# A change to a kernel

A Trainium2 kernel in Tile. Each change is traced through the code before it is run; then its result is given, and at the end why.

## The inputs

From the reference program:

~~~python
kernel_name = 'mk_sandwich_d2_jaxref_r4_e142e5'
~~~

The reference program's inputs, by name, type and shape:

~~~text
L0_attn_x: float32 [4, 1024, 256]
L0_attn_Wq: float32 [256, 256]
L0_attn_Wk: float32 [256, 256]
L0_attn_Wv: float32 [256, 256]
L0_attn_proj: float32 [256, 64]
L0_ffn_gate_w: float32 [8, 256]
L0_ffn_w_gate: float32 [8, 256, 352]
L0_ffn_w_up: float32 [8, 256, 352]
L0_ffn_w_down: float32 [8, 352, 256]
L0_ffn_sw_gate: float32 [256, 704]
L0_ffn_sw_up: float32 [256, 704]
L0_ffn_sw_down: float32 [704, 256]
L1_attn_Wq: float32 [256, 1024]
L1_attn_Wk: float32 [256, 1024]
L1_attn_Wv: float32 [256, 1024]
L1_attn_Wo: float32 [1024, 256]
L1_ffn_ln1_g: float32 [256]
L1_ffn_ln1_b: float32 [256]
L1_ffn_Wqkv: float32 [256, 768]
L1_ffn_Wproj: float32 [256, 256]
L1_ffn_ln2_g: float32 [256]
L1_ffn_ln2_b: float32 [256]
L1_ffn_Wgate: float32 [256, 8]
L1_ffn_W1: float32 [8, 256, 1024]
L1_ffn_b1: float32 [8, 1024]
L1_ffn_W2: float32 [8, 1024, 256]
L1_ffn_b2: float32 [8, 256]
~~~

## The kernel

This version passes the check below. Parts that the changes do not touch are left out, as marked.

~~~python
import math
from contextlib import ExitStack
import concourse.bass as bass
import concourse.tile as tile
from concourse import mybir
from concourse._compat import with_exitstack
from concourse.masks import make_causal_mask, make_identity, make_upper_triangular
F32 = mybir.dt.float32
BF16 = mybir.dt.bfloat16
I32 = mybir.dt.int32
AF = mybir.ActivationFunctionType
ALU = mybir.AluOpType
ENGINES = {mybir.EngineType.PE, mybir.EngineType.DVE, mybir.EngineType.Activation}
AX = mybir.AxisListType
PSUM = bass.MemoryType.PSUM
DRAM = bass.MemoryType.DRAM
P = 128
D = 256
NC = D // P
B = 4
L = 1024
TPB = L // P
# ... lines 23 to 29 left out
H3, HD3 = 16, 64
# ... lines 31 to 35 left out
MASK = -(2.0**100)
def chunks(width):
    return [(i, min(P, width - i * P)) for i in range((width + P - 1) // P)]
class Ctx:
    def __init__(self, ctx, tc):
        self.tc, self.nc = tc, tc.nc
        nc = tc.nc
        self.const = ctx.enter_context(tc.tile_pool(name="const", bufs=1))
        self.small = ctx.enter_context(tc.tile_pool(name="small", bufs=3))
        self.turn = 0
        self.ident = self.const.tile([P, P], F32, name="ident")
        make_identity(nc, self.ident)
        self.mask = self.const.tile([P, P], F32, name="causal")
        make_causal_mask(nc, self.mask, MASK)
        self.ident16 = self.const.tile([P, P], BF16, name="ident16")
        nc.vector.tensor_copy(self.ident16, self.ident)
        self.mask16 = self.const.tile([P, P], BF16, name="causal16")
        nc.vector.tensor_copy(self.mask16, self.mask)
        self.mhalf = self.const.tile([P, TPB], F32, name="mhalf")
        nc.gpsimd.memset(self.mhalf, -0.5)
        self.rev = self.const.tile([P, TPB, E], F32, name="rev")
        for e in range(E):
            nc.gpsimd.memset(self.rev[:, :, e : e + 1], float(E - e))
    def open_psum(self, ctx, name, banks=0):
        self.banks = banks
        self.psum = ctx.enter_context(self.tc.tile_pool(name=name, bufs=2, space=PSUM, reuse_waits="tile"))
    def big(self, name):
        return self.psum.tile([P, 1024], F32, tag="big", name=name)
    def bank(self, name):
        return self.psum.tile([P, 512], F32, tag="bank", name=name, bufs=self.banks)
    def tr(self, name):
        if self.banks:
            return self.bank(name)
        return self.psum.tile([P, 512], F32, tag="tr", name=name)
    def acc(self, name):
        if self.banks:
            return self.bank(name)
        return self.psum.tile([P, 512], F32, tag="acc", name=name)
    def copy(self, out, in_):
        self.turn ^= 1
        if self.turn:
            self.nc.vector.tensor_copy(out, in_)
        else:
            self.nc.scalar.copy(out, in_)
    def stats(self, rows, kept=""):
        nc, n = self.nc, len(rows)
        st = self.small.tile([P, TPB, 6], F32, tag="st", name="st")
        bufs = 8 if kept else 3
        mv = self.small.tile([P, TPB, 2], F32, tag="mv" + kept, name="mv", bufs=bufs)
        ve = self.small.tile([P, TPB], F32, tag="ve", name="ve")
        rstd = self.small.tile([P, TPB], F32, tag="rstd" + kept, name="rstd", bufs=bufs)
# ... lines 87 to 97 left out
    def add_normalised(self, x, rows, pool):
        nc, n = self.nc, len(rows)
        mv, rstd = self.stats(rows)
        shift = self.small.tile([P, TPB], F32, tag="shift", name="shift")
# ... lines 102 to 110 left out
    def transposed(self, out, rows, affine=None):
        nc = self.nc
        for c in range(NC):
            for j in range(0, len(rows), 4):
                n = min(4, len(rows) - j)
                ps = self.tr("ps_t")
                for k in range(n):
                    nc.tensor.transpose(
                        ps[:, k * P : (k + 1) * P],
                        rows[j + k][:, c * P : (c + 1) * P],
                        self.ident,
                    )
                to = out[:, c, j * P : (j + n) * P]
                if affine is None:
                    self.copy(to, ps[:, : n * P])
# ... lines 126 to 141 left out
    def router(self, ps):
        lg = self.small.tile([P, TPB, E], F32, tag="lg", name="lg")
        self.nc.vector.tensor_copy(lg.rearrange("p a e -> p (a e)"), ps[:, : TPB * E])
        return self.softmax(lg)
    def softmax(self, lg):
        nc, small = self.nc, self.small
        m = small.tile([P, TPB], F32, tag="lgm", name="lgm")
        nc.vector.tensor_reduce(m, lg, AX.X, ALU.max)
        nc.vector.tensor_tensor(lg, lg, self.wide(m), ALU.subtract)
        sc = small.tile([P, TPB, E], F32, tag="sc", name="sc")
        nc.scalar.activation(sc, lg, AF.Exp)
        s = small.tile([P, TPB], F32, tag="lgs", name="lgs")
        nc.vector.tensor_reduce(s, sc, AX.X, ALU.add)
        nc.vector.reciprocal(s, s)
        nc.vector.tensor_tensor(sc, sc, self.wide(s), ALU.mult)
        return sc
    @staticmethod
    def wide(a):
        return a.unsqueeze(2).to_broadcast([P, TPB, E])
    def top(self, sc):
        nc, small = self.nc, self.small
        m = small.tile([P, TPB], F32, tag="topm", name="topm")
        nc.vector.tensor_reduce(m, sc, AX.X, ALU.max)
        eq = small.tile([P, TPB, E], F32, tag="topeq", name="topeq")
        nc.vector.tensor_tensor(eq, sc, self.wide(m), ALU.is_equal)
        nc.vector.tensor_tensor(eq, eq, self.rev, ALU.mult)
        r = small.tile([P, TPB], F32, tag="topr", name="topr")
        nc.vector.tensor_reduce(r, eq, AX.X, ALU.max)
        oh = small.tile([P, TPB, E], F32, tag="oh", name="oh", bufs=6)
        nc.vector.tensor_tensor(oh, self.rev, self.wide(r), ALU.is_equal)
        return oh
    def top2(self, sc):
        first = self.top(sc)
        rest = self.small.tile([P, TPB, E], F32, tag="rest", name="rest")
# ... lines 176 to 185 left out
class LinearAttention:
    def __init__(self, k, pool, Wq, Wk, WvT, proj):
        nc = k.nc
        self.k, self.pool = k, pool
        wq = per_chunk(nc, pool, Wq, "l0_wq", tag="xn", bufs=2)
        wk = per_chunk(nc, pool, Wk, "l0_wk", tag="xn", bufs=2)
        pr = per_chunk(nc, pool, proj, "l0_proj")
        self.wvT = per_chunk(nc, pool, WvT, "l0_wvT")
        self.m = []
        for w, name in ((wq, "l0_mq"), (wk, "l0_mk")):
            m = pool.tile([P, NC, PF], F32, name=name)
            ps = k.acc("ps_m")
            for c in range(NC):
                for ec in range(NC):
                    nc.tensor.matmul(
                        ps[:, c * PF : (c + 1) * PF],
                        w[:, ec, c * P : (c + 1) * P],
                        pr[:, ec, :],
                        start=(ec == 0),
                        stop=(ec == NC - 1),
                    )
            k.copy(m.rearrange("p c f -> p (c f)"), ps[:, : NC * PF])
            self.m.append(m)
# ... lines 209 to 215 left out
    def batch(self, x, b):
# ... lines 217 to 226 left out
        ps = k.big("ps_q")
# ... lines 228 to 235 left out
        ps = k.acc("ps_k")
# ... lines 237 to 244 left out
        ps = k.acc("ps_kx")
# ... lines 246 to 253 left out
        k.copy(kxT.rearrange("p c f -> p (c f)"), ps[:, : NC * PF])
        kv = pool.tile([PF, D + 1], F32, tag="kv", name="kv", bufs=2)
        nc.gpsimd.memset(kv[:, D : D + 1], 1.0)
        ps = k.acc("ps_kv")
# ... lines 258 to 262 left out
        k.copy(kv[:, :D], ps[:PF, :D])
        y = xn
        for j in range(TPB):
# ... lines 266 to 269 left out
            z = k.small.tile([P, 1], F32, tag="z", name="z")
            nc.vector.tensor_scalar(z, ps[:, D : D + 1], 1e-8, None, ALU.add)
            nc.vector.reciprocal(z, z)
            nc.scalar.activation(y[:, j, :], ps[:, :D], AF.Copy, scale=z)
        k.add_normalised(rows, [y[:, j, :] for j in range(TPB)], pool)
class SwigluMoe:
    GROUP = 4
    WIDE = 2 * P
# ... lines 278 to 281 left out
    def __init__(self, k, ctx, gateT, w_gate, w_up, w_down, sw_gate, sw_up, sw_down):
# ... lines 283 to 287 left out
        dram = ctx.enter_context(tc.tile_pool(name="moe_slots", bufs=1, space=DRAM))
        self.rows_in = dram.tile([NT * P + 1, D], F32, name="moe_in")
        self.slots_out = dram.tile([self.BLOCKS * self.WIDE, D], F32, name="moe_out")
# ... lines 291 to 316 left out
        self.part = numbers("part", [1], [[0, 1]], mult=1)
        self.column = numbers("column", [P], [[1, P]])
        self.token = numbers("token", [NT], [[P, NT]], base=-n, mult=1)
        self.before = pool.tile([P, E, E], F32, name="moe_before")
# ... lines 321 to 338 left out
    def route(self, x, b):
        k, nc, pool = self.k, self.k.nc, self.pool
        at = slice(b * TPB, (b + 1) * TPB)
# ... lines 342 to 355 left out
        ps = k.tr("ps_logits")
# ... lines 357 to 359 left out
        mask = k.small.tile([P, TPB, E], F32, tag="mask", name="mask", bufs=2)
        nc.vector.tensor_tensor(mask, first, second, ALU.add)
        comb = k.small.tile([P, TPB, E], F32, tag="comb", name="comb", bufs=2)
        nc.vector.tensor_tensor(comb, mask, sc, ALU.mult)
        s = k.small.tile([P, TPB], F32, tag="combs", name="combs")
        nc.vector.tensor_reduce(s, comb, AX.X, ALU.add)
        nc.vector.tensor_scalar(s, s, 1e-20, None, ALU.add)
        nc.vector.reciprocal(s, s)
        nc.vector.tensor_tensor(comb, comb, k.wide(s), ALU.mult)
        nc.vector.tensor_scalar(comb, comb, ROUTE_SCALE, None, ALU.mult)
        m2 = mask.rearrange("p a e -> p (a e)")
        ps = k.tr("ps_count")
# ... lines 372 to 374 left out
        before = k.small.tile([P, TPB, E], F32, tag="before", name="before", bufs=2)
# ... lines 376 to 384 left out
        count = k.small.tile([P, TPB, E], F32, tag="count", name="count", bufs=2)
# ... lines 386 to 389 left out
        t = k.small.tile([P, TPB, E], F32, tag="pick", name="pick", bufs=2)
        for i, oh in enumerate((first, second)):
            nc.gpsimd.tensor_copy(self.hot[:, at, i, :], oh)
            for out, values in ((self.rank, count), (self.weight, comb)):
                nc.vector.tensor_tensor(t, values, oh, ALU.mult)
                nc.vector.tensor_reduce(out[:, at, i], t, AX.X, ALU.add)
    def place(self):
# ... lines 397 to 408 left out
        def rows(a, m):
            return a.unsqueeze(1).to_broadcast([P, m, a.shape[1]])
        over = tt(
            new(E, n), self.seen.unsqueeze(2).to_broadcast([P, E, n]), self.full, ALU.is_gt
# ... lines 413 to 417 left out
        for i, out in enumerate(self.rows):
            each, at = (F2, (i - 1) * P) if i else (P, 0)
            row = new(nb)
            nc.vector.tensor_scalar(row, expert, float(each), float(at), ALU.mult, ALU.add)
            nc.vector.tensor_scalar(out, row, self.part, None, ALU.add)
# ... lines 423 to 427 left out
        slot = summed(tt(new(2 * NT, E), hot, rows(first, 2 * NT), ALU.mult))
# ... lines 429 to 437 left out
        ps = k.acc("ps_src")
# ... lines 439 to 448 left out
    def swiglu(self, xT, cols, wg, wu):
# ... lines 450 to 452 left out
        for f, n in chunks(F2):
            ps = k.big("ps_gu")
            for half, w in ((0, wg), (1, wu)):
                for c in range(NC):
                    nc.tensor.matmul(
                        ps[:n, half * 512 : half * 512 + W],
# ... lines 459 to 468 left out
        ps = k.acc("ps_y")
# ... lines 470 to 477 left out
    def always(self, b):
        k, nc = self.k, self.k.nc
        for g0 in range(0, TPB, self.GROUP):
            for h, (wg, wu, wd) in enumerate(self.shared):
                hT = self.swiglu(self.xT[b], slice(g0 * P, (g0 + self.GROUP) * P), wg, wu)
                for t0 in range(0, self.GROUP, 2):
# ... lines 484 to 486 left out
                    if h == 0:
                        k.copy(y, ps)
# ... lines 489 to 506 left out
    def chosen(self, j):
        k, nc, pool = self.k, self.k.nc, self.work
        at = slice(j * self.WIDE, (j + 1) * self.WIDE)
        wg, wu, wd = self.got.pop(j)
# ... lines 511 to 518 left out
        xT = self.pool.tile([P, NC, L], F32, tag="moe_xT", name="moe_xTb", bufs=self.KEPT)
        ps = k.tr("ps_xin")
        for c in range(NC):
            for t in range(2):
                nc.tensor.transpose(
                    ps[:, (2 * c + t) * P : (2 * c + t + 1) * P],
                    xin[:, t, c * P : (c + 1) * P], k.ident,
                )
        k.copy(xT[:, :, : self.WIDE], ps.rearrange("p (c t) -> p c t", c=NC))
        hT = self.swiglu(xT, slice(0, self.WIDE), wg, wu)
        ps = self.down(hT, 0, wd)
        y = pool.tile([P, 2, D], F32, tag="moe_yb", name="moe_yb", bufs=2)
        k.copy(y.rearrange("p t d -> p (t d)"), ps)
        nc.scalar.dma_start(self.slots_out[at, :].rearrange("(s p) d -> p s d", p=P), y)
    def combine(self, x, b):
        k, nc, pool = self.k, self.k.nc, self.work
        for n0 in range(b * TPB, (b + 1) * TPB, self.GROUP):
            tiles = range(n0, n0 + self.GROUP)
            got = self.pool.tile([P, TPB, D], F32, tag="moe_xn", name="moe_got", bufs=2)
            for n in tiles:
                for i in range(2):
                    t = got[:, 2 * (n - n0) + i, :]
                    nc.gpsimd.indirect_dma_start(
                        out=t, out_offset=None, in_=self.slots_out,
                        in_offset=bass.IndirectOffsetOnAxis(ap=self.dest[:, n, i : i + 1], axis=0),
                    )
                    y = self.y[:, n, :]
                    nc.vector.scalar_tensor_tensor(
                        y, t, self.weight[:, n, i : i + 1], y, ALU.mult, ALU.add
                    )
            k.add_normalised([x[:, n, :] for n in tiles], [self.y[:, n, :] for n in tiles], pool)
    def run(self, x):
        with self.k.tc.tile_pool(name="moe_work", bufs=1, reuse_waits="tile") as pool:
            self.work, self.got = pool, {}
            self.route(x, B - 1)
            self.place()
            self.always(B - 2)
            for j in range(self.BLOCKS):
                self.chosen(j)
                if j + self.AHEAD < self.BLOCKS:
                    self.fetch(j + self.AHEAD)
            self.always(B - 1)
            for b in range(B):
                self.combine(x, b)
# ... lines 563 to 569 stand in the diff
        self.wk = per_chunk(nc, pool, Wk, "l1_wk")
        self.wv = per_chunk(nc, pool, Wv, "l1_wv")
        self.wo = pool.tile([P, self.NP, D], F32, name="l1_wo")
        nc.sync.dma_start(self.wo, Wo.rearrange("(c p) n -> p c n", p=P))
        self.wide_mask = pool.tile([P, 512], F32, name="l1_mask")
        nc.vector.memset(self.wide_mask, 0.0)
        nc.vector.tensor_copy(self.wide_mask[:, 512 - P :], k.mask)
# ... lines 577 to 582 stand in the diff
        with self.k.tc.manual_schedule(engines=ENGINES):
            for j in range(TPB):
                self.measure(x, 0, j)
            for j in range(TPB):
                self.norm(x, 0, j)
                self.flip(0, j)
            for w in range(3):
                self.project(0, 0, w)
            self.scores(steps[0])
            for n, step in enumerate(steps):
# ... lines 593 to 599 stand in the diff
                        self.measure(x, b + 1, at)
                    if 0 <= at - 5 < TPB:
                        self.norm(x, b + 1, at - 5)
                    if 0 <= at - 7 < TPB:
                        self.flip(b + 1, at - 7)
                after = n // TPB + 1
# ... lines 606 to 619 stand in the diff
                    self.finish(B - 1, j)
                if j >= 2:
                    self.add(x, B - 1, j - 2, kept)
    def measure(self, x, b, j):
        if j == 0:
            self.xn[b] = self.pool.tile([P, TPB, D], F32, tag="xn", name="xn3", bufs=2)
            self.xT[b] = self.pool.tile([P, NC, L], F32, tag="xT", name="xT3", bufs=2)
        self.st[b, j] = self.k.stats([x[:, b * TPB + j, :]], "3")
    def norm(self, x, b, j):
        row = x[:, b * TPB + j, :]
        self.k.normalise(self.xn[b][:, j, :], row, self.st.pop((b, j)), 0)
    def flip(self, b, j):
        k, nc = self.k, self.k.nc
        ps = k.bank("ps_t")
        for c in range(NC):
            nc.tensor.transpose(
                ps[:, c * P : (c + 1) * P], self.xn[b][:, j, c * P : (c + 1) * P], k.ident
            )
        k.copy(
            self.xT[b][:, :, j * P : (j + 1) * P],
            ps[:, : NC * P].rearrange("p (c t) -> p c t", c=NC),
        )
    def project(self, b, hp, which):
        k, nc, pool, xT = self.k, self.k.nc, self.pool, self.xT[b]
        if which == 2:
            t = pool.tile([P, TPB, 2, HD3], F32, tag="v", name="v", bufs=2)
            for h in range(0, TPB, 4):
                ps = k.bank("ps_v")
                for j in range(4):
                    for c in range(NC):
                        nc.tensor.matmul(
                            ps[:, j * P : (j + 1) * P], xT[:, c, (h + j) * P : (h + j + 1) * P],
                            self.wv[:, c, hp * P : (hp + 1) * P],
                            start=(c == 0), stop=(c == NC - 1),
                        )
                k.copy(t[:, h : h + 4].rearrange("p j a d -> p (j a d)"), ps)
            self.v[b, hp] = t
            return
        w, name = ((self.wq, "qT"), (self.wk, "kT"))[which]
        t = pool.tile([P, L], F32, tag=name, name=name, bufs=2)
        for h in range(0, L, 512):
            ps = k.bank("ps_qk")
            for c in range(NC):
                nc.tensor.matmul(
                    ps, w[:, c, hp * P : (hp + 1) * P], xT[:, c, h : h + 512],
                    start=(c == 0), stop=(c == NC - 1),
                )
            if which == 0:
                nc.scalar.activation(t[:, h : h + 512], ps, AF.Copy, scale=1.0 / math.sqrt(HD3))
            else:
                nc.vector.tensor_copy(t[:, h : h + 512], ps)
        self.qk[b, hp] = (*self.qk.get((b, hp), ()), t)
    def scores(self, step):
        k, nc, pool = self.k, self.k.nc, self.pool
        b, hp, i = step
        qT, kT = self.qk[b, hp]
        n = (i + 1) * P
        parts, nms = [], []
# ... lines 678 to 684 stand in the diff
                    ps[a][:, :w], qT[rows, i * P : (i + 1) * P], kT[rows, c : c + w],
                    start=True, stop=True,
                )
            nm = k.small.tile([P, 2], F32, tag="nm3", name="nm", bufs=6)
# ... lines 689 to 706 stand in the diff
            )
        sums = self.sums[b, hp, i // self.G]
        es = [pool.tile([P, L], F32, tag="e", name="e", bufs=4)[:, :n] for _ in range(2)]
        for c, w, ps, sign in parts:
            for a in range(2):
                nc.scalar.activation(
                    es[a][:, c : c + w], ps[a][:, :w], AF.Exp, bias=nm[:, a : a + 1], scale=sign,
                    accum_out=sums[:, i % self.G, a, c // 512 : c // 512 + 1],
                )
# ... lines 716 to 752 stand in the diff
        del self.e[step]
        eT, v = self.eT.pop(step), self.v[b, hp]
        if i % self.G == 0:
            self.o = k.psum.tile([P, 512], F32, tag="o", name="ps_o", bufs=1)
        at = i % self.G * P
        for t in range(i + 1):
            for a in range(2):
                nc.tensor.matmul(
                    self.o[a * HD3 : (a + 1) * HD3, at : at + P], v[:, t, a, :],
                    eT[a * (i + 1) + t],
                    start=(t == 0), stop=(t == i),
                )
        if i % self.G == self.G - 1:
            part = b, i // self.G
            if hp == 0:
# ... lines 768 to 774 stand in the diff
        at = j % self.G * P
        for hp in range(self.NP):
            nc.tensor.matmul(
                ps[:, :D], self.oT[b, j // self.G][:, hp, at : at + P], self.wo[:, hp, :],
                start=(hp == 0), stop=(hp == self.NP - 1),
            )
        row = self.xn[b][:, j, :]
        nc.vector.tensor_tensor(row, ps[:, :D], row, ALU.add)
        self.added[b, j] = k.stats([row], "3")
    def add(self, x, b, j, kept):
        k, nc, n = self.k, self.k.nc, b * TPB + j
        t = self.pool.tile([P, D], F32, tag="lnout", name="lnout", bufs=3)
        k.normalise(t, self.xn[b][:, j, :], self.added.pop((b, j)), 0)
        nc.gpsimd.tensor_tensor(x[:, n, :], x[:, n, :], t, ALU.add)
        if j % 2:
            nc.sync.dma_start(kept[:, n - 1 : n + 1, :], x[:, n - 1 : n + 1, :])
class RopeBlock:
    SLOT = 32
    PER = P // SLOT
    NG = H4 // PER
    VW = HD4 + 1
    LEAD = 12
    BUSY = {mybir.EngineType.PE, mybir.EngineType.DVE, mybir.EngineType.Activation,
            mybir.EngineType.Pool}
    def __init__(self, k, ctx, keep, w):
        nc, tc = k.nc, k.tc
        self.k = k
        self.keep = keep
        self.affine1 = self.pair_of(w["ln1_g"], w["ln1_b"], "ln1")
        self.affine2 = self.pair_of(w["ln2_g"], w["ln2_b"], "ln2")
        self.wgate = per_chunk(nc, keep, w["Wgate"], "wgate")
        self.dest = keep.tile([P, NT, 2], I32, name="dest")
        self.gates = keep.tile([P, NT, 2], F32, name="gates")
        self.src = keep.tile([P, SLOTS // P], I32, name="src")
        dram = ctx.enter_context(tc.tile_pool(name="slots", bufs=1, space=DRAM))
        self.rows_in = dram.tile([NT * P + 1, D], F32, name="rows_in")
        self.slots_out = dram.tile([ROWS, D], F32, name="slots_out")
        pool = self.pool = ctx.enter_context(tc.tile_pool(name="rope", bufs=1, reuse_waits="tile"))
        self.psum = ctx.enter_context(tc.tile_pool(name="psum4", bufs=1, space=PSUM, reuse_waits="tile"))
        self.wqkv = per_chunk(nc, pool, w["Wqkv"], "wqkv")
        self.wproj = per_chunk(nc, pool, w["Wproj"], "wproj")
        self.cos = pool.tile([P, TPB, 4, HD4 // 2], F32, name="cos")
        self.sin = pool.tile([P, TPB, 4, HD4 // 2], F32, name="sin")
        nc.sync.dma_start(self.cos, w["cos"])
# ... lines 819 to 853 left out
        nc.sync.dma_start(
            self.rows_in[NT * P :, :].rearrange("p (h d) -> p h d", d=P),
            zero[:1].unsqueeze(1).to_broadcast([1, NC, P]),
        )
        nc.sync.dma_start(
            self.slots_out[:P, :].rearrange("p (h d) -> p h d", d=P),
            zero.unsqueeze(1).to_broadcast([P, NC, P]),
        )
        nc.gpsimd.memset(self.kpad[:, :, HD4 : HD4 + 1], 1.0)
        self.values = []
        for j in range(2):
            v = pool.tile([P, TPB, H4 * self.VW + self.SLOT - self.VW], F32, name=f"v4_{j}")
            nc.gpsimd.memset(v, 1.0)
            self.values.append(v)
        self.kT, self.qT, self.norm, self.nms, self.os = {}, {}, {}, {}, {}
# ... lines 869 to 876 left out
    def pair_of(self, g, b, name):
        out = []
        for src, s in ((g, "g"), (b, "b")):
            t = self.keep.tile([P, NC], F32, name=f"{name}_{s}")
            with self.k.nc.allow_non_contiguous_dma(reason="a vector over partitions"):
# ... lines 882 to 884 left out
    def bank(self, tag):
        if tag == "misc":
            self.turns += 1
            tag = self.spare[self.turns % len(self.spare)]
        bufs = {"main": 4, "exp": 3, "sums": 1}[tag]
        return self.psum.tile([P, 512], F32, tag=tag, name=f"ps_{tag}", bufs=bufs)
    def new(self, shape, name, bufs):
        return self.pool.tile([P, *shape], F32, tag=name, name=name, bufs=bufs)
    def run(self, x):
        self.x = x
        blocks = [(b, h) for b in range(B) for h in range(TPB // 4)]
        groups = [(b, h, g) for b, h in blocks for g in range(self.NG)]
        sets_a = [(*bhg, *s) for bhg in groups for s in self.maxima_of(*bhg[1:])]
        sets_b = [(*bhg, t) for bhg in groups for t in self.keys_of(bhg[1])]
        steps = []
        for n in range(len(sets_b) + self.LEAD):
            a = n if n < len(sets_a) else None
            q = n - self.LEAD if n >= self.LEAD else None
            steps += [(a, q, None)] if a is None or q is None else [(a, q, 0), (a, q, 1)]
        at_a, at_b = {}, {}
        for n, (a, q, _) in enumerate(steps):
            at_a[a] = at_b[q] = n
        self.queue(blocks, groups, sets_a, sets_b, at_a, at_b)
        with self.k.tc.manual_schedule(engines=self.BUSY):
# ... lines 909 to 912 left out
            for n, (a, q, half) in enumerate(steps):
                alone = half is None
                parts_a, parts_b = [], []
                if a is not None:
# ... lines 917 to 919 left out
                    heads = range(self.PER) if alone else (2 * half, 2 * half + 1)
                    parts_a = [self.open_a(s, r, "exp" if alone and r > 1 else "main")
                               for r in heads]
                if q is not None:
                    s = sets_b[q]
                    if half != 1:
                        self.must(("query", *s[:3]))
                        et = self.new([self.PER, 512], "et", 3)
                    heads = range(self.PER) if alone else (2 - 2 * half, 3 - 2 * half)
                    parts_b = [self.open_b(s, r, "main" if alone and r > 1 else "exp")
                               for r in heads]
                    if half != 1 and len(behind) > 1:
                        self.values_b(*behind.pop(0))
                    for r, ps in parts_b:
                        self.exp_b(s, et, r, ps)
                    if half != 0:
# ... lines 936 to 939 left out
                self.between(n, half)
# ... lines 941 to 944 left out
    class Task:
        def __init__(self, name, due, fn, bank, after, soonest):
            self.name, self.due, self.fn, self.bank = name, due, fn, bank
            self.after, self.soonest = after, soonest
    def queue(self, blocks, groups, sets_a, sets_b, at_a, at_b):
# ... lines 950 to 954 left out
        sums = {}
        for n, s in enumerate(sets_b):
            sums[s[:3]] = at_b.get(n + 2, at_b[len(sets_b) - 1] + 1)
        end = {bh: sums[(*bh, self.NG - 1)] for bh in blocks}
        def add(name, due, fn, *args, bank=True, after=(), soonest=-10**6):
            self.tasks[name] = self.Task(name, due, lambda: fn(*args), bank, after, soonest)
        def ago(name, order, n, back):
            return [(name, *order[n - back])] if n >= back else []
        tiles = [(b, 4 * h + j) for b, h in blocks for j in range(4)]
        pairs = [(b, i // 2) for b, i in tiles[::2]]
        free = [0, 0]
        for n, (b, i) in enumerate(tiles):
# ... lines 967 to 969 left out
            if n >= 4:
                apart = (begin - first[(*blocks[n // 4 - 1], 0)]) / 4
            d = begin - 1 - (3 - j) * max(6, min(12, apart))
            if j == 0:
                if n >= 12:
                    free[0] = end[blocks[n // 4 - 3]] + 1
                if n >= 16:
                    free[1] = end[blocks[n // 4 - 4][0], TPB // 4 - 1] + 1
                add(("stats", b, h), d - 28, self.stats_of, b, h, bank=False,
                    after=ago("rows", tiles, n, 5))
            add(("rows", b, i), d - 16, self.rows_of, b, i, bank=False,
# ... lines 981 to 987 left out
            add(("rotate", b, i), d - 7, self.rotate, b, i, bank=False,
                after=[("qkv1", b, i), *ago("pads", tiles, n, 1)])
            add(("pads", b, i), d - 5, self.pads, b, i, bank=False,
# ... lines 991 to 995 left out
        for n, bhg in enumerate(groups):
            s = last[bhg]
            add(("nms", *bhg), s + 1, self.gather, *bhg, bank=False,
                after=ago("query", groups, n, 1), soonest=s)
            add(("query", *bhg), s + 2, self.augment, *bhg, after=[("nms", *bhg)], soonest=s + 1)
            s = sums[bhg]
            add(("of", *bhg), s + 4, self.sums_of, *bhg, soonest=s + 2,
                after=ago("oT", pairs, n // 4 * 2 + 1, 2))
        for n, (b, u) in enumerate(pairs):
            h, j = divmod(u, 2)
            s = end[b, h] + 5 + 2 * j
            add(("oT", b, u), s + 1, self.turn_out, b, u,
                after=[("of", b, h, g) for g in range(self.NG)] + ago("proj", pairs, n, 2),
                soonest=s)
            add(("proj", b, u), s + 4, self.project, b, u, after=[("oT", b, u)], soonest=s + 2)
            for i in (2 * u, 2 * u + 1):
                add(("stats2", b, i), s + 6 + i % 2, self.stats2_of, b, i, bank=False,
                    after=[("proj", b, u)], soonest=s + 4)
            if j == 1:
                add(("rstd2", b, h), s + 8, self.rstd2_of, b, h, bank=False,
                    after=[("stats2", b, 4 * h + v) for v in range(4)], soonest=s + 5)
            s = end[b, h] + 15 + 4 * j
            for i in (2 * u, 2 * u + 1):
                sent = ago("t2T", pairs, n, 2)
                add(("t2", b, i), s + 2 + i % 2, self.t2_of, b, i, bank=False,
# ... lines 1021 to 1026 left out
        for b in range(B):
# ... lines 1028 to 1030 left out
            for n, (name, part, bank) in enumerate(self.routing(b)):
                name = ("route", b, *name)
                add(name, e + 2 * n + 2, part, bank=bank, after=before, soonest=e + 2 * n)
# ... lines 1034 to 1043 left out
    def drain(self, which):
        for t in sorted(self.tasks.values(), key=lambda t: t.due):
            if which(t) and t.name in self.tasks:
                self.one(t)
    def between(self, n, half):
        ways = [(False, 24), (True, -2)] if half == 0 else [(False, 24), (True, 24), (True, 8)]
        for bank, ahead in ways:
            can = [
                t for t in self.tasks.values()
                if t.bank == bank and t.soonest <= n and t.due <= n + ahead
# ... lines 1054 to 1062 left out
    def open_a(self, s, r, tag):
        b, h, g, i, c, w = s
        ps = self.bank(tag)
# ... lines 1066 to 1071 left out
    def max_a(self, s, r, ps):
        b, h, g, i, c, w = s
        nc = self.k.nc
        if (b, h, g) not in self.nms:
            self.nms[b, h, g] = self.new([h + 1, 4, self.PER], f"nm4{h}", 2)
        out, own = self.nms[b, h, g][:, c // 512, i % 4, r : r + 1], ps[:, :w]
        if c + w == (i + 1) * P:
            nc.vector.tensor_tensor_reduce(
                out=own, in0=own, in1=self.wide_mask[:, 512 - w :], scale=-1.0,
                scalar=-MASK, op0=ALU.add, op1=ALU.min, accum_out=out,
# ... lines 1082 to 1084 left out
    def gather(self, b, h, g):
        nc = self.k.nc
        nm = self.nms.pop((b, h, g))
        own = self.mpad.rearrange("p (i r) d -> p i r d", i=4)[:, :, :, HD4]
        if h == 0:
            nc.vector.tensor_copy(own, nm[:, 0])
        else:
            nc.vector.tensor_tensor(own, nm[:, 0], nm[:, 1], ALU.min)
    def augment(self, b, h, g):
        nc = self.k.nc
        pt = self.bank("misc")
        for j in range(4):
            nc.tensor.transpose(
                pt[:, j * P : (j + 1) * P],
                self.mpad[:, j * self.PER : (j + 1) * self.PER, :].rearrange("p r d -> p (r d)"),
                self.k.ident,
            )
        q = self.qT[b, h][:, g, :]
        nc.vector.tensor_tensor(q, q, pt, ALU.add)
# ... lines 1104 to 1106 left out
    def open_b(self, s, r, tag):
# ... lines 1108 to 1110 left out
        ps = self.bank(tag)[:, : 512 - off]
# ... lines 1112 to 1127 left out
    def values_b(self, s, et):
# ... lines 1129 to 1131 left out
        if t == first:
            self.sums = self.bank("sums")
        for r in range(self.PER):
            at = r * self.SLOT
            v0 = (g * self.PER + r) * self.VW
            self.k.nc.tensor.matmul(
                self.sums[at : at + self.SLOT, off:],
                self.values[b % 2][:, t, v0 : v0 + self.SLOT], et[:, r, off:],
                start=(t == first), stop=(t == last),
            )
        if t == last:
            o = self.os[b, h, g] = self.new([512], "os", 3)
            self.k.nc.scalar.copy(o, self.sums)
    def stats_of(self, b, h):
# ... lines 1146 to 1155 left out
        half = self.k.mhalf[:, :4]
        tt(t, var, self.eps, ALU.add)
        tt(r1, t, half, ALU.pow)
# ... lines 1159 to 1161 left out
        tt(r2, t, half, ALU.pow)
# ... lines 1163 to 1182 left out
    def turn_to(self, rows):
        ps = self.bank("misc")
        for c in range(NC):
            for j, row in enumerate(rows):
                to = (2 * c + j) * P
                self.k.nc.tensor.transpose(
                    ps[:, to : to + P], row[:, c * P : (c + 1) * P], self.k.ident
                )
        return ps
    def turn_rows(self, b, u):
        ps = self.turn_to([self.hs.pop((b, i)) for i in (2 * u, 2 * u + 1)])
        hT = self.hTs[b, u] = self.new([NC, 2 * P], "hT4", 2)
        self.affine_to(hT, ps, self.affine1)
    def qkv(self, b, i, a):
        nc = self.k.nc
        half = 3 * D // 2
# ... lines 1199 to 1202 left out
        ps = self.bank("misc")
        for c in range(NC):
            nc.tensor.matmul(
                ps[:, :half], hT[:, c, :], self.wqkv[:, c, a * half : (a + 1) * half],
                start=(c == 0), stop=(c == NC - 1),
            )
        nc.scalar.copy(to, ps[:, :half])
    def rotate(self, b, i):
        nc = self.k.nc
        qkv = self.rows.pop((b, i))
# ... lines 1213 to 1217 left out
        for s in range(2):
            nc.gpsimd.tensor_tensor(
                tb[:, :, :, s, :], qk[:, :, :, 1 - s, :],
                sin[:, :, s, :].unsqueeze(1).to_broadcast([P, H4, 2, h2]),
                ALU.mult,
            )
        nc.vector.tensor_tensor(
            ta, qkv[:, :, : 2 * HD4],
            self.cos[:, i].rearrange("p a d -> p (a d)").unsqueeze(1).to_broadcast([P, H4, 2 * HD4]),
            ALU.mult,
        )
        v = self.values[b % 2][:, i, : H4 * self.VW].rearrange("p (h d) -> p h d", h=H4)
        nc.gpsimd.tensor_copy(v[:, :, :HD4], qkv[:, :, 2 * HD4 :])
        self.turned[b, i] = ta, tb
    def pads(self, b, i):
        ta, tb = self.turned.pop((b, i))
# ... lines 1234 to 1238 left out
    def to_slots(self, b, i, a):
# ... lines 1240 to 1244 left out
        pt = self.bank("misc")
        for g in range(self.NG):
            nc.tensor.transpose(
                pt[:, g * P : (g + 1) * P],
                pad[:, g * self.PER : (g + 1) * self.PER, :].rearrange("p h d -> p (h d)"),
                self.k.ident,
            )
        out = to[key][:, :, i % 4 * P : (i % 4 + 1) * P]
        pt = pt.rearrange("p (g t) -> p g t", g=self.NG)
        nc.scalar.copy(out, pt)
    def sums_of(self, b, h, g):
        nc = self.k.nc
        ps = self.bank("misc")
        o = self.os.pop((b, h, g))
        for j in range(4):
            nc.tensor.transpose(
                ps[:, j * P : (j + 1) * P], o[:, j * P : (j + 1) * P], self.k.ident
# ... lines 1262 to 1264 left out
        nc.vector.reciprocal(r, o4[:, :, :, HD4])
        if g == 0:
            self.outs[b, h] = self.new([4, self.NG, self.PER, HD4], "o4", 1)
        nc.vector.tensor_tensor(
            self.outs[b, h][:, :, g], o4[:, :, :, :HD4],
            r.unsqueeze(3).to_broadcast([P, 4, self.PER, HD4]), ALU.mult,
        )
    def turn_out(self, b, u):
        o = self.outs[b, u // 2]
        ps = self.turn_to(
            [o[:, i].rearrange("p g r d -> p (g r d)") for i in (u % 2 * 2, u % 2 * 2 + 1)]
        )
        oT = self.oTs[b, u] = self.new([NC, 2, P], "oT4", 2)
        self.k.nc.scalar.copy(oT.rearrange("p c j t -> p (c j t)"), ps)
    def project(self, b, u):
        oT = self.oTs.pop((b, u))
        pp = self.bank("misc")
        for j in range(2):
            for c in range(NC):
                self.k.nc.tensor.matmul(
                    pp[:, j * D : (j + 1) * D], oT[:, c, j, :], self.wproj[:, c, :],
# ... lines 1286 to 1297 left out
    def rstd2_of(self, b, h):
        tt = self.k.nc.gpsimd.tensor_tensor
        mv = self.mv2.pop((b, h))
# ... lines 1301 to 1317 left out
        ps = self.turn_to([self.t2[b, i] for i in (2 * u, 2 * u + 1)])
        t = self.t2T[b, u] = self.new([NC, 2 * P], "t2T", 1)
        self.affine_to(t, ps, self.affine2)
    def logits_of(self, b, u):
# ... lines 1322 to 1324 left out
        xT = self.t2T.pop((b, u))
        ps = self.bank("misc")
# ... lines 1327 to 1335 left out
    def routing(self, b):
        k, nc, pool, small = self.k, self.k.nc, self.pool, self.k.small
        own = {}
        def scores():
            own["sc"] = k.softmax(self.lg.pop(b))
        def first():
            own["oh"] = [k.top(own["sc"])]
        def second():
            sc = own["sc"]
            rest = small.tile([P, TPB, E], F32, tag="rest", name="rest")
            nc.vector.scalar_tensor_tensor(rest, own["oh"][0], -2.0, sc, ALU.mult, ALU.add)
            own["oh"].append(k.top(rest))
        def mask():
            own["mask"] = small.tile([P, TPB, E], F32, tag="mask", name="mask", bufs=2)
            nc.vector.tensor_tensor(own["mask"], *own["oh"], ALU.add)
        def counts():
            m2 = own["mask"].rearrange("p a e -> p (a e)")
            ps = self.bank("misc")
# ... lines 1354 to 1358 left out
        def befores():
            both = own["both"]
            before = own["before"] = small.tile(
# ... lines 1362 to 1372 left out
        def slots():
            count = own["count"] = small.tile([P, TPB, E], F32, tag="count", name="count", bufs=2)
            nc.vector.tensor_tensor(count, own["both"][:, 0], own["before"], ALU.add)
            slot = own["slot"] = small.tile([P, TPB, E], F32, tag="slot", name="slot", bufs=2)
            nc.vector.tensor_tensor(slot, count, self.first, ALU.add)
        def choice(i):
            oh = own["oh"][i]
            t = small.tile([P, TPB, E], F32, tag="pick", name="pick", bufs=2)
            def pick(values, name):
                out = small.tile([P, TPB], F32, tag=name, name=name)
                nc.vector.tensor_tensor(t, values, oh, ALU.mult)
# ... lines 1384 to 1394 left out
        def sort():
            at = slice(b * TPB, (b + 1) * TPB)
# ... lines 1397 to 1399 left out
            tt(self.dest[:, at, 0], s0, s1, ALU.min)
            tt(self.dest[:, at, 1], s0, s1, ALU.max)
            tt(to[0], s0, s1, ALU.is_lt)
            tt(to[1], s0, s1, ALU.is_ge)
            for n, (a, c) in enumerate(((g0, g1), (g1, g0))):
                tt(to[2], to[0], a, ALU.mult)
                tt(to[3], to[1], c, ALU.mult)
                tt(self.gates[:, at, n], to[2], to[3], ALU.add)
# ... lines 1408 to 1413 left out
        def table(tiles):
            ps = self.bank("misc")
# ... lines 1416 to 1432 left out
        parts = [((name,), part, name == "counts") for name, part in parts]
# ... lines 1434 to 1438 left out
def gelu_experts(k, block, w, out, x, kept):
# ... lines 1440 to 1443 left out
    with ExitStack() as ctx:
        pool = ctx.enter_context(tc.tile_pool(name="experts", bufs=1, reuse_waits="tile"))
        b1 = pool.tile([P, E, nf], F32, name="b1")
        with nc.allow_non_contiguous_dma(reason="biases over partitions"):
            nc.sync.dma_start(b1, w["b1"].rearrange("e (f p) -> p e f", p=P))
        b2 = pool.tile([P, E, D], F32, name="b2")
        nc.sync.dma_start(
            b2.rearrange("p e d -> p (e d)"),
            w["b2"].rearrange("e d -> (e d)").partition_broadcast(P),
# ... lines 1453 to 1462 left out
        for e in range(E):
# ... lines 1464 to 1468 left out
            for s in range(nslot):
                at = e * nslot + s
                nc.gpsimd.indirect_dma_start(
                    out=xin[:, s, :], out_offset=None, in_=block.rows_in,
                    in_offset=bass.IndirectOffsetOnAxis(ap=block.src[:, at : at + 1], axis=0),
# ... lines 1474 to 1494 left out
                    )
                nc.vector.tensor_tensor(y[:, s, :], ps[:, :D], b2[:, e, :], ALU.add)
            if e == E - 1:
                for n in range(NT):
                    add_slot(n, 0, block.slots_out[: P + e * CAP, :])
            nc.scalar.dma_start(
                block.slots_out[P + e * CAP : P + (e + 1) * CAP, :].rearrange(
                    "(s p) d -> p s d", p=P
                ),
                y,
            )
        G = 4
        for n0 in range(0, NT, G):
            xo = pool.tile([P, G, D], F32, tag="xo", name="xo", bufs=3)
            nc.sync.dma_start(xo, kept[:, n0 : n0 + G, :])
            for n in range(n0, n0 + G):
                add_slot(n, 1, block.slots_out)
            rows = [x[:, n, :] for n in range(n0, n0 + G)]
            k.add_normalised([xo[:, j, :] for j in range(G)], rows, pool)
            nc.sync.dma_start(out[:, n0 : n0 + G, :], xo)
@with_exitstack
def sandwich(ctx, tc, w, out):
    nc = tc.nc
    k = Ctx(ctx, tc)
    x = k.const.tile([P, NT, D], F32, name="x")
    src = w["x"].rearrange("b (n p) d -> p (b n) d", p=P)
    for b in range(B):
        nc.sync.dma_start(x[:, b * TPB : (b + 1) * TPB, :], src[:, b * TPB : (b + 1) * TPB, :])
    out = out.rearrange("b (n p) d -> p (b n) d", p=P)
    dram = ctx.enter_context(tc.tile_pool(name="kept", bufs=1, space=DRAM))
    kept = dram.tile([P, NT, D], F32, name="kept")
    with ExitStack() as stage:
        k.open_psum(stage, "psum1")
        moe = SwigluMoe(
            k, stage, w["gateT"], w["w_gate"], w["w_up"], w["w_down"],
            w["sw_gate"], w["sw_up"], w["sw_down"],
        )
        with tc.tile_pool(name="first", bufs=1, reuse_waits="tile") as pool:
            lin = LinearAttention(k, pool, w["Wq0"], w["Wk0"], w["WvT0"], w["proj"])
            lin.batch(x, 0)
            for b in range(B - 1):
                lin.batch(x, b + 1)
                moe.route(x, b)
                if b:
# ... lines 1539 to 1547 stand in the diff
            block = RopeBlock(k, rope, keep, w)
            block.run(x)
        with ExitStack() as stage:
            k.open_psum(stage, "psum5")
            gelu_experts(k, block, w, out, x, kept)
def rope_tables():
    import numpy as np
    f = np.float32
    inv = f(1.0) / np.power(f(10000.0), np.arange(0, HD4, 2, dtype=f) / f(HD4))
    ang = np.arange(L, dtype=f)[:, None] * inv
    sin, cos = np.sin(ang), np.cos(ang)
    s = f(1.0 / math.sqrt(HD4))
    tables = (
        np.stack([cos * s, cos * s, cos, cos], 1),
        np.stack([-sin * s, sin * s, -sin, sin], 1),
    )
    return [
        np.ascontiguousarray(t.reshape(TPB, P, 4, HD4 // 2).transpose(1, 0, 2, 3)) for t in tables
    ]
def kernel(**inputs):
    import numpy as np
    import concourse.bacc as bacc
    from concourse.bass_utils import run_bass_kernel_spmd
    cos, sin = rope_tables()
    given = {
        "x": inputs["L0_attn_x"],
        "Wq0": inputs["L0_attn_Wq"],
        "Wk0": inputs["L0_attn_Wk"],
        "WvT0": np.asarray(inputs["L0_attn_Wv"]).T,
        "proj": inputs["L0_attn_proj"],
        "gateT": np.asarray(inputs["L0_ffn_gate_w"]).T,
        "w_gate": inputs["L0_ffn_w_gate"],
        "w_up": inputs["L0_ffn_w_up"],
        "w_down": inputs["L0_ffn_w_down"],
        "sw_gate": inputs["L0_ffn_sw_gate"],
        "sw_up": inputs["L0_ffn_sw_up"],
        "sw_down": inputs["L0_ffn_sw_down"],
        "Wq1": inputs["L1_attn_Wq"],
        "Wk1": inputs["L1_attn_Wk"],
        "Wv1": inputs["L1_attn_Wv"],
        "Wo1": inputs["L1_attn_Wo"],
        "ln1_g": inputs["L1_ffn_ln1_g"],
        "ln1_b": inputs["L1_ffn_ln1_b"],
        "Wqkv": inputs["L1_ffn_Wqkv"],
# ... lines 1592 to 1615 left out
~~~

## The check

Each version is built for the chip and then run in the instruction-level simulator with its race detector on. The run must end, and the outputs must be finite and agree with the reference within bounds. A version can fail by a data race, a semaphore race, a deadlock, NaN or inf, wrong values, a read of memory that it has not written, or a refusal by the build. The simulator fills memory that was never written with NaN and refuses most reads of bytes that still belong to an earlier tile. Tile gives a tile its slot at its first write; tiles of one tag take their slots in the order in which the code first writes them, while other ready work may be reordered; a deadlock over slots is found when the kernel is built.

## Change 1, to the kernel above

~~~diff
--- before.py
+++ after.py
@@ -563,7 +563,8 @@
 class CausalAttention:
     NP = H3 // 2
     G = 4
-    def __init__(self, k, pool, Wq, Wk, Wv, Wo):
+    SB = 4
+    def __init__(self, k, pool, dram, Wq, Wk, Wv, Wo):
         nc = k.nc
         self.k, self.pool = k, pool
         self.wq = per_chunk(nc, pool, Wq, "l1_wq")
@@ -577,6 +578,9 @@
         self.xn, self.xT, self.qk, self.v, self.oT = {}, {}, {}, {}, {}
         self.st, self.added = {}, {}
         self.e, self.eT, self.o, self.sums, self.r = {}, {}, {}, {}, {}
+        self.r_there = [
+            dram.tile([2, self.G, P], F32, name=f"l1_r{g}") for g in range(TPB // self.G)
+        ]
     def run(self, x, kept):
         pairs = [(b, hp) for b in range(B) for hp in range(self.NP)]
         steps = [(b, hp, i) for b, hp in pairs for i in range(TPB)]
@@ -593,7 +597,9 @@
                 b, hp, i = step
                 if n + 1 < len(steps):
                     self.scores(steps[n + 1])
-                self.turn(step, 0)
+                if n > 0:
+                    self.values(steps[n - 1])
+                self.turn(step)
                 if b + 1 < B:
                     at = n % (self.NP * TPB) - (self.NP - 3) * TPB
                     if 0 <= at < TPB:
@@ -606,14 +612,11 @@
                 if 2 <= i < 5 and after < len(pairs):
                     self.project(*pairs[after], i - 2)
                 if b > 0:
-                    at = hp * TPB + i - 1
+                    at = hp * TPB + i
                     if 0 <= at < TPB:
                         self.finish(b - 1, at)
                     if 0 <= at - 2 < TPB:
                         self.add(x, b - 1, at - 2, kept)
-                if n > 0:
-                    self.values(steps[n - 1])
-                self.turn(step, 1)
             self.values(steps[-1])
             for j in range(TPB + 2):
                 if j < TPB:
@@ -678,7 +681,9 @@
         for c in range(0, n, 512):
             w = min(512, n - c)
             last = c + w == n
-            ps = [k.bank("ps_s") for _ in range(2)]
+            ps = [
+                k.psum.tile([P, 512], F32, tag="s", name="ps_s", bufs=self.SB) for _ in range(2)
+            ]
             for a in range(2):
                 rows = slice(a * HD3, (a + 1) * HD3)
                 nc.tensor.matmul(
@@ -689,18 +694,16 @@
             for a in range(2):
                 s = ps[a][:, :w]
                 if last:
+                    least = nms[0][:, a : a + 1] if nms else -MASK
                     nc.vector.tensor_tensor_reduce(
                         out=s, in0=s, in1=self.wide_mask[:, 512 - w :], scale=-1.0,
-                        scalar=-MASK, op0=ALU.add, op1=ALU.min, accum_out=nm[:, a : a + 1],
+                        scalar=least, op0=ALU.add, op1=ALU.min, accum_out=nm[:, a : a + 1],
                     )
                 else:
                     nc.vector.tensor_reduce(nm[:, a : a + 1], s, AX.X, ALU.max, negate=True)
             parts.append((c, w, ps, -1.0 if last else 1.0))
             nms.append(nm)
-        nm = nms[0]
-        if len(nms) > 1:
-            nm = k.small.tile([P, 2], F32, tag="nm3", name="nm", bufs=6)
-            nc.vector.tensor_tensor(nm, nms[0], nms[1], ALU.min)
+        nm = nms[-1]
         if i % self.G == 0:
             self.sums[b, hp, i // self.G] = k.small.tile(
                 [P, self.G, 2, i // self.G + 1], F32, tag=f"sums{i // self.G}", name="sums", bufs=2
@@ -716,37 +719,39 @@
         self.e[step] = [e[:, t * P : (t + 1) * P] for e in es for t in range(i + 1)]
         self.eT[step] = []
         if i % self.G == self.G - 1:
-            sums = self.sums.pop((b, hp, i // self.G))
-            r = k.small.tile([P, self.G, 2], F32, tag="r3", name="r3", bufs=2)
-            if i // self.G:
-                nc.vector.tensor_tensor(r, sums[:, :, :, 0], sums[:, :, :, 1], ALU.add)
-                nc.vector.reciprocal(r, r)
-            else:
-                nc.vector.reciprocal(r, sums[:, :, :, 0])
-            wide = pool.tile([P, self.G, 2, HD3], F32, tag="rw", name="rw", bufs=1)
-            nc.gpsimd.tensor_copy(wide, r.unsqueeze(3).to_broadcast([P, self.G, 2, HD3]))
-            self.r[step] = wide
-    def turn(self, step, half):
+            self.totals(step)
+    def totals(self, step):
+        k, nc = self.k, self.k.nc
+        b, hp, i = step
+        g = i // self.G
+        sums = self.sums.pop((b, hp, g))
+        r = k.small.tile([P, self.G, 2], F32, tag="r3", name="r3", bufs=2)
+        if g:
+            nc.vector.tensor_tensor(r, sums[:, :, :, 0], sums[:, :, :, 1], ALU.add)
+            nc.vector.reciprocal(r, r)
+        else:
+            nc.vector.reciprocal(r, sums[:, :, :, 0])
+        there = self.r_there[g]
+        with nc.allow_non_contiguous_dma(reason="a transpose of 8 columns"):
+            for a in range(2):
+                nc.sync.dma_start(there[a].rearrange("j q -> q j"), r[:, :, a])
+        rT = self.r[b, hp, g] = self.pool.tile([P, self.G * P], F32, tag="rT", name="rT", bufs=3)
+        for a in range(2):
+            nc.sync.dma_start(
+                rT[a * HD3 : (a + 1) * HD3],
+                there[a].rearrange("j q -> (j q)").partition_broadcast(HD3),
+            )
+    def turn(self, step):
         k, nc, pool = self.k, self.k.nc, self.pool
         blocks = self.e[step]
-        banks = [blocks[c : c + 4] for c in range(0, len(blocks), 4)]
-        at = len(banks) // 2
-        for some in banks[at:] if half else banks[:at]:
+        for c in range(0, len(blocks), 4):
+            some = blocks[c : c + 4]
             pt = k.bank("ps_eT")
             for j, block in enumerate(some):
                 nc.tensor.transpose(pt[:, j * P : (j + 1) * P], block, k.ident)
             eT = pool.tile([P, 512], F32, tag="eT", name="eT", bufs=8)
             k.copy(eT[:, : len(some) * P], pt[:, : len(some) * P])
             self.eT[step] += [eT[:, j * P : (j + 1) * P] for j in range(len(some))]
-        if half == 1 and step in self.r:
-            wide = self.r.pop(step)
-            pt = k.bank("ps_r")
-            for j in range(self.G):
-                nc.tensor.transpose(
-                    pt[:, j * P : (j + 1) * P], wide[:, j].rearrange("p a d -> p (a d)"), k.ident
-                )
-            self.rT = pool.tile([P, self.G * P], F32, tag="rT", name="rT", bufs=2)
-            nc.scalar.copy(self.rT, pt)
     def values(self, step):
         k, nc, pool = self.k, self.k.nc, self.pool
         b, hp, i = step
@@ -768,7 +773,9 @@
                 self.oT[part] = pool.tile(
                     [P, self.NP, self.G * P], F32, tag="oT", name="oT", bufs=2
                 )
-            nc.vector.tensor_tensor(self.oT[part][:, hp, :], self.o, self.rT, ALU.mult)
+            oT = self.oT[part][:, hp, :]
+            k.copy(oT, self.o)
+            nc.gpsimd.tensor_tensor(oT, oT, self.r.pop((b, hp, i // self.G)), ALU.mult)
     def finish(self, b, j):
         k, nc = self.k, self.k.nc
         ps = k.bank("ps_wo")
@@ -1539,9 +1546,9 @@
                     moe.always(b - 1)
         moe.run(x)
     with ExitStack() as stage:
-        k.open_psum(stage, "psum3", banks=7)
+        k.open_psum(stage, "psum3", banks=7 - CausalAttention.SB)
         pool = stage.enter_context(tc.tile_pool(name="attn", bufs=1, reuse_waits="tile"))
-        attn = CausalAttention(k, pool, w["Wq1"], w["Wk1"], w["Wv1"], w["Wo1"])
+        attn = CausalAttention(k, pool, dram, w["Wq1"], w["Wk1"], w["Wv1"], w["Wo1"])
         attn.run(x, kept)
     with tc.tile_pool(name="keep", bufs=1, reuse_waits="tile") as keep:
         with ExitStack() as rope:
~~~

### Trace

1. The hunks, in order.
- The class gains `SB = 4`, and `__init__` gains a `dram` argument.
- `self.r_there` is two DRAM tiles `[2, 4, 128]` F32, named `l1_r0` and `l1_r1`.
- The loop now runs `scores(n+1)`, `values(n-1)`, `turn(n)`. `finish` moves one step earlier, with `at = hp * TPB + i`.
- The score banks move from tag "bank" to tag "s" with 4 bufs.
- The second chunk's reduction takes `least`, a `[P, 1]` slice, as its `scalar`, and the separate `min` disappears.
- `totals` sends `r` to DRAM and reads it back into `rT` (tag "rT", bufs 3). The tile "rw" and the PE transposes of it go.
- `turn` loses its halves.
- `values` copies `self.o` into `oT` and multiplies there on GpSimd by `self.r.pop(...)`.
- `sandwich` passes `banks=7 - SB` and `dram`.

2. PSUM space. `banks` becomes 3, so tag "bank" has 3 slots, "s" has 4 and "o" has 1. Each tile is 512 F32 = 2 KiB, one bank, and the total is 8 of 8. `tr` and `acc` go to `bank` when `banks` is nonzero, and the printed methods of this stage use no `big`. The count fits exactly.

3. Can the "s" slots deadlock? For i=0..3, n is 128..512, one chunk, two tiles. For i=4..7 there are two chunks, four tiles, all live until the exps after the chunk loop. Step i=7 takes four slots, and its exps free them in the same call. The next `scores` waits only for exps written earlier. PE, DVE and ACT are under `manual_schedule(engines=ENGINES)`, which keeps this written order, and here every wait for an "s" slot points to earlier code. Five tiles are never needed at once, and four suffice.

4. The "bank" slots drop to 3. In `turn` at i=7 there are 16 blocks, four banks, each read by `k.copy` directly after its transposes. `flip`, `project` and `finish` also evacuate each bank in the same call. At most one is held by unfinished code, so three slots only affect overlap.

5. The minimum. For i=5: chunk 0 has w=512 and c+w=512≠768, so `nms[0]` = −max. Chunk 1 has w=256 and is last. Its elements become −(s + mask), and the `min` starts from `nms[0][:, a : a + 1]`. The result is min(−max0, −max1), which the old separate `tensor_tensor(..., ALU.min)` produced. `nm = nms[-1]` is that value. For i=3, n=512, `nms` is empty and `least` is −MASK = 2^100, the old seed. Masked elements become about 2^100, lose to the minimum, and exp with scale −1 gives 0.

6. Is a `[P, 1]` scalar legal there? in0 is PSUM, in1 is SBUF, and `least` is an F32 SBUF column from partition 0. The Trainium skill (VectorE) says a scalar operand is either an immediate or a [P, 1] operand read per partition. Only one tensor input is in PSUM, and all start in quadrant 0. The prior write of `nms[0]` is a DVE reduction on the same tile, so Tile sees the read if the builder registers this argument as an operand. The builder's signature is not printed. This remains the main residual doubt, not a fault. Tag "nm3" has 6 bufs against at most two new ones per step.

7. Loop order, first trips. At n=0: `scores(steps[1])`, no `values`, `turn(steps[0])` fills `eT`. At n=1: `scores(steps[2])`, then `values(steps[0])` pops that list, then `turn(steps[1])`. The last step is popped by `self.values(steps[-1])`. `turn` appends the same banks in the same order as the two halves did, so `eT[a * (i + 1) + t]` still picks the right block.
The "e" tag has 4 bufs: `scores(n+1)` takes two while step n's two wait for `turn(n)`. Step n−1's tiles were read by `turn(n-1)` before. The "eT" tag holds at most four for n−1 and then four for n, and 8 suffice.

8. `oT` has 2 bufs. Part (b,0) is first written in `values(b,0,3)`, now at the iteration of i=4 and before `finish`. Does `finish` still need (b−1,0) there? With `at = i` at hp=0, `finish(b-1, 3)` runs at i=3, one iteration earlier. Part (b,1) comes with `values(b,0,7)` at hp=1, i=0, while `finish(b-1, 7)` was at hp=0, i=7. Had `at` stayed `i - 1`, the slot would have waited for later PE code. The new `at` closes it.

9. Is `finish(b-1, 0)` now too early? At hp=0, i=0 of b, `values(steps[n-1])`, which is (b−1,7,7), has already run in that iteration. `finish` for j=0..3 reads part 0, complete since hp=7, i=3 was consumed. j=4 at i=4 reads part 1, written at i=0. Every producer precedes its reader. `add(b-1, at-2)` ends at hp=1, i=1, and `xn[b+1]` is not created until step 40 of 64, so that slot is free.

10. The round trip of `r`. `there[a].rearrange("j q -> q j")` is [128, 4] and `r[:, :, a]` is [128, 4], so shapes agree: there[a,j,q] = r[q,j,a]. The read flattens j,q to 512 and broadcasts to 64 partitions, giving rT[a·64+d, j·128+q] = r[q,j,a]. `self.o` has rows `a * HD3` and column `at = i % self.G * P`, so the layouts match.
All 8·128 values are written before they are read, half by half. The 4-byte runs are within `allow_non_contiguous_dma`. The contiguous broadcast read resembles `b2`'s.

11. What orders the DRAM read after the write? Both are on `nc.sync`, and the skill's DMA page says one queue does not order a DMA that reads what another writes; a completion wait is needed. `there` is a Tile pool tile, so its accesses are tracked and the read gets that wait, likewise the next overwrite after earlier reads. Eight steps pass between uses of one g. The two tiles do not share a slot in the bufs=1 pool.

12. `rT` lifetime. `totals` runs inside `scores` of i=3 or 7, and `values` of the same step multiplies two iterations later. Groups are four steps apart, so about one is live against 3 bufs. Keys `(b, hp, g)` match between the store and the pop. For g=1 every `sums` entry with c//512 of 0 and 1 is written, since n>512 from i=4.

13. The new ending of `values`. `k.copy(oT, self.o)` reads PSUM on DVE or ACT into SBUF. GpSimd then multiplies two SBUF tensors, never PSUM, in place with identical patterns. The next group's first matmul into "o" waits for the copy. `finish` reads `oT` after the tracked GpSimd write. SBUF: "rw" (2 KiB) goes and one `rT` (2 KiB) comes, a net of zero.

14. Weighing. No slot cycle, unordered access or wrong layout appears. The riskiest new access is the DRAM round trip, closed by `there = self.r_there[g]` being a tracked tile. Next comes the pointer `scalar`, where a refusal or a missed dependency is conceivable but shown by no line. The forecast is that the version passes.

Verdict before the run: it passes the check (chance of passing: 82 in 100).

### Result

The version passed the check. It also gave the right result on a Trainium2 chip.

## Why change 1 passed

A near version deadlocked:

~~~text
DeadlockException: Deadlock detected!
Tile oT_9349 (needed by I-9350, InstTensorCopy from kernel.py::77) is waiting for a slot of tag 'oT' (without tag= or offset=, a tile's tag is its name) of pool 'attn' (bufs=2); all of that tag's slots are held by oT_6064, oT_6306.
Tile ps_v_9382 (needed by I-9383, InstMatmult from kernel.py::653) is waiting for a slot of tag 'bank' of pool 'psum3' (bufs=3); all of that tag's slots are held by ps_eT_9359, ps_eT_9366, ps_v_9372.
If the tiles on a line above must be live at the same time, raise bufs= for their tag or give some of them another tag.
  line 1619, in kernel: with tile.TileContext(nc) as tc:
~~~

From that version to this one:

~~~diff
--- before.py
+++ after.py
@@ -613,5 +613,5 @@
                     self.project(*pairs[after], i - 2)
                 if b > 0:
-                    at = hp * TPB + i - 1
+                    at = hp * TPB + i
                     if 0 <= at < TPB:
                         self.finish(b - 1, at)
~~~

The riskiest spot is tag `oT`, which has `bufs=2`. The change moves `self.values(steps[n - 1])` ahead of `finish`. At b=1, hp=0, i=4, `values` needs a tile for part (1,0), while (0,0) and (0,1) hold both slots. The slot of (0,0) comes free only after the last `finish` that reads it, `finish(0, 3)`.

With `at = hp * TPB + i`, that call runs at i=3, one iteration earlier. Likewise `finish(b - 1, 7)` runs at hp=0, i=7, before `values` takes the tile for part (b,1) at hp=1, i=0.

The near version kept `i - 1`, so `finish(0, 3)` came at i=4, behind `values`. The message fits: `oT_9349` waits for `oT_6064` and `oT_6306`. The names `ps_eT` and `ps_v` on the "bank" line fit `turn` and then `project(..., 2)` at i=4, both ahead of `finish`. That the tiles are parts (1,0), (0,0) and (0,1) is likely, since the message names no parts. The rule comes from code and message: under `manual_schedule` the DVE copy that waits on the `oT` slot stands ahead of later DVE copies that empty the banks, and an ACT copy into `eT` comes behind one of these, since tiles of one tag take their slots in the order in which the code first writes them; so PE runs out of `bank` slots and cannot reach `finish`, the reader that would free the `oT` slot.

The older kernel also used `i - 1`, but there `values` came after `finish` in each iteration, which protected it.

The trace in hindsight. The forecast was right. Step 8 decided it, down to the counterfactual that with `i - 1` the slot would wait for later code; it stated this for part (b,1), and the near version likely met the same fault earlier, at part (b,0). Recounting agrees: 3 + 4 + 1 = 8 banks, four `ps_eT` banks at i=7, `add` ending at hp=1, i=1, `xn[b + 1]` from step 40, `rw` out and one `rT` in at 2 KiB each. Step 6 rested on an unprinted builder signature; the pass settles that the pointer `scalar` is accepted and gives right values. Step 11's tracked DRAM wait is settled by the clean race check, and the chip result was right too.

To carry over. When a change moves a call that takes a new tile ahead of calls that read older tiles of that tag under a manual schedule, list for each slot the last reader and check that for at least one slot it is written before the new tile's first write.
